# A change to a kernel

A Trainium2 kernel in raw Bass. Each change is traced through the code before it is run; then its result is given, and at the end why.

## The inputs

From the reference program:

~~~python
kernel_name = 'mk_vit_tower_cls_d2_tok_img768_r4_f303fc'
~~~

The reference program's inputs, by name, type and shape:

~~~text
x: float32 [64, 3, 84, 84]
cls_tok: float32 [1, 1, 192]
L0_tok_stem_w: float32 [96, 3, 4, 4]
L0_tok_stem_b: float32 [96]
L0_tok_bn1_g: float32 [96]
L0_tok_bn1_b: float32 [96]
L0_tok_bn1_m: float32 [96]
L0_tok_bn1_v: float32 [96]
L0_tok_off_w: float32 [32, 96, 4, 4]
L0_tok_off_b: float32 [32]
L0_tok_dcn_w: float32 [192, 96, 4, 4]
L0_tok_dcn_b: float32 [192]
L0_tok_bn2_g: float32 [192]
L0_tok_bn2_b: float32 [192]
L0_tok_bn2_m: float32 [192]
L0_tok_bn2_v: float32 [192]
L0_attn_qkv_weight: float32 [576, 192]
L0_attn_proj_weight: float32 [192, 192]
L0_ffn_w1: float32 [768, 192]
L0_ffn_b1: float32 [768]
L0_ffn_alpha_w1: float32 [768]
L0_ffn_alpha_a1: float32 [192]
L0_ffn_w2: float32 [192, 768]
L0_ffn_b2: float32 [192]
L0_ffn_alpha_w2: float32 [192]
L0_ffn_alpha_a2: float32 [768]
L1_attn_qkv_w: float32 [576, 192]
L1_attn_qkv_b: float32 [576]
L1_attn_out_w: float32 [192, 192]
L1_attn_out_b: float32 [192]
L1_attn_rel_pos_emb: float32 [33, 16]
L1_ffn_Ws: float32 [192, 8]
L1_ffn_bs: float32 [8]
L1_ffn_W1: float32 [8, 192, 768]
L1_ffn_b1: float32 [8, 768]
L1_ffn_W2: float32 [8, 768, 192]
L1_ffn_b2: float32 [8, 192]
~~~

## The kernel

This version passes the check below. Parts that the changes do not touch are left out, as marked.

~~~python
import numpy as np
import concourse.bass as bass
from concourse import mybir
from contextlib import ExitStack
F32 = mybir.dt.float32
BF16 = mybir.dt.bfloat16
U32 = mybir.dt.uint32
I32 = mybir.dt.int32
ALU = mybir.AluOpType
ACT = mybir.ActivationFunctionType
AX = mybir.AxisListType
B, CIN, IMG = 64, 3, 84
# ... lines 13 to 16 left out
POS = G2 * G2
TOK = POS + 1
TAPS = KP * KP
C1, D = 96, 192
IPT = 4
NT = B // IPT
TT = IPT * TOK
TP = IPT * POS
# ... lines 25 to 27 left out
H, DH = 12, 16
KC = 96
FF, FM = 768, 6
E = 8
NREL, MAXREL = 2 * TOK - 1, 16
NS = (B * TOK + E * 127) // 128
EPS = 1e-5
SLOPE = 0.01
MAGIC = 12582912.0
def view(ap, dims, off=0, whole=False):
    return bass.AP(ap.tensor, ap.offset + off, ([] if whole else [list(ap.ap[0])]) + [list(d) for d in dims])
def build(nc, io, out, debug_stage=None):
    ctx = ExitStack()
    with ctx:
        def sb(name, shape, dt=F32, scope=ctx):
            return scope.enter_context(nc.sbuf_tensor(name, shape, dt))
        def sem(name):
            return ctx.enter_context(nc.semaphore(name))
        psum = ctx.enter_context(nc.psum_tensor("psum", [128, 8, 512], F32))
        bank = [psum[:, i, :] for i in range(8)]
        ident = sb("ident", [128, 128])
        eps = sb("eps", [128, D])
        mhalf = sb("mhalf", [128, D])
        h = sb("h", [TT, NT, D])
# ... lines 52 to 59 stand in the diff
        s1 = sb("s1", [128, FM])
        fb1 = sb("fb1", [128, FM])
# ... lines 62 to 72 left out
        tick = sb("tick", [1, 1])
# ... lines 74 to 115 left out
        blk = ExitStack()
        a2 = lambda name, shape, dt=F32: [sb(f"{name}{u}", shape, dt, scope=blk) for u in range(2)]
        stat = a2("stat", [TT, 6])
        mv = a2("mv", [TT, 2])
# ... lines 120 to 136 stand in the diff
        smax = a2("smax", [TT, H])
        prob = a2("prob", [TT, H, TOK])
# ... lines 139 to 144 stand in the diff
        bmask = sb("bmask", [TT, 2 * H, IPT], scope=blk)
        xq = a2("xq", [TT, D], BF16)
        xqT = sb("xqT", [KC, 2, IPT * TT], BF16, scope=blk)
        gel = a2("gel", [128, IPT * TT])
        hq = view(qkx[0][:].bitcast(BF16), [[IPT * TT, FM], [1, IPT * TT]])
        f2 = osb
        blk.close()
# ... lines 152 to 207 left out
        dcn_ready = sem("dcn_ready")
        dleak_ready = sem("dleak_ready")
# ... lines 210 to 218 stand in the diff
                 "mxn_ready lg_ready lmax_ready lsh_ready lex_ready lsum_ready cand_ready candm_ready cmax_ready pmax_ready "
                 "hot_ready rk_ready rank_ready cnt_ready plan slot_ready owner_ready zero_in scat_done "
                 "hout xgT_tr xgT_evac hid_ready hgel_ready hT_tr hTa_evac hTb_evac y_ready y_evac gath_done").split()
        S = {k: sem(k) for k in names}
        qr_out = [sem(f"qr_out{u}") for u in range(2)]
        rel_in = [sem(f"rel_in{u}") for u in range(2)]
        xg_in = [sem(f"xg_in{u}") for u in range(2)]
        y_out = [sem(f"y_out{u}") for u in range(2)]
        TG = IPT + TAPS
# ... lines 228 to 233 stand in the diff
                 (wstem, "stem_rows"), (woff, "off_w"), (wdcn, "dcn_w")]
        NPAR = len(small) + 2 + IPT
        weights = [(wqkv[0], "qkv0"), (wqkv[1], "qkv1"), (wproj[0], "proj0"), (wproj[1], "proj1"), (mask, "mask"),
                   (sel, "sel"), (fb1, "f_b1"), (fb2, "f_b2"), (tri, "tri"), (rev, "rev"), (upto, "upto"),
# ... lines 238 to 242 left out
        NL = len(late) + 2
# ... lines 244 to 247 left out
        def bcast(name, dst):
            src = io[name]
            if src.shape[0] == 1 and dst.shape[0] > 1:
                n = int(np.prod(src.shape))
# ... lines 252 to 257 stand in the diff
                eng.dma_start(xcol[u][64 * r + 1:64 * r + 49, :, :], io["xcol"][bass.ds(t, 1), r, :, :, :]).then_inc(x_in[u], 16)
        @block.sync
        def _(sp):
            load_x(sp, 0, 0)
            for dst, name in small:
                src = io[name]
                if name == "off_b":
                    src = bass.AP(src.tensor, src.offset, [[0, TP], [1, 2 * TAPS]])
                sp.dma_start(dst[:], src).then_inc(par_in, 16)
# ... lines 267 to 288 left out
            for dst, name in late:
                sp.dma_start(dst[:], bcast(name, dst)).then_inc(S["attn_par"], 16)
            for u in range(2):
                sp.dma_start(ke[u][:, :, TOK:], io["rel_emb"]).then_inc(S["attn_par"], 16)
            for dst, name in ((w1, "e_w1"), (w2, "e_w2"), (eb2, "e_b2")):
                sp.dma_start(dst[:], io[name]).then_inc(S["moe_in"], 16)
            with sp.Fori(0, NT - 1, 2) as t0:
                for u in range(2):
                    t = t0 + u
# ... lines 298 to 305 stand in the diff
                                     view(scr[bass.ds(t, 1), :], [[H * NREL - 1, TOK], [NREL, H], [1, TOK]],
                                          i * TOK * H * NREL + TOK - 1, whole=True)).then_inc(rel_in[u], 16)
# ... lines 308 to 310 left out
            with sp.Fori(0, NS - 3, 2) as j0:
# ... lines 312 to 325 left out
        def _(pool):
# ... lines 327 to 347 left out
            def ln_root(i, t, u, mvt, rst):
                n = i * NT + t + 1
                pool.wait_ge(S["ln_stat"], n)
                g.tensor_tensor(rst[u][:], mvt[u][:, 1:2], eps[:TT, 0:1], ALU.add).then_inc(S["ln_eps"], 1)
                pool.wait_ge(S["ln_eps"], n)
                g.tensor_tensor(rst[u][:], rst[u][:], mhalf[:TT, 0:1], ALU.pow).then_inc(S["ln_rstd"], 1)
# ... lines 354 to 359 left out
            def attention(l):
                with pool.Fori(0, NT - 1, 2) as t0:
                    for u in range(2):
                        ln_root(2 * l, t0 + u, u, mv, rstd)
                    if l == 0:
                        for u in range(2):
                            n = t0 + u + 1
                            pool.wait_ge(S["hv_ready"], n)
                            g.tensor_tensor(hvar[u][:], hvar[u][:], epsdh[:], ALU.add).then_inc(S["hv_eps"], 1)
                            pool.wait_ge(S["hv_eps"], n)
                            g.tensor_tensor(hvar[u][:], hvar[u][:], mhalf[:TT, 0:2 * H], ALU.pow).then_inc(S["hrstd_ready"], 1)
                            pool.wait_ge(S["hrstd_ready"], n)
                            g.tensor_tensor(qmask[u][:], view(hvar[u][:], [[1, 2 * H], [0, IPT]]),
                                            view(maskdh[:], [[0, 2 * H], [1, IPT]]), ALU.mult).then_inc(S["qmask_ready"], 1)
                    for u in range(2):
                        n = l * NT + t0 + u + 1
                        if l == 0:
                            pool.wait_ge(S["qmask_ready"], n)
                        pool.wait_ge(S["cen_ready"], n)
# ... lines 379 to 393 stand in the diff
                g.memset(xgT[u][KC:KC + 1, :, :], 1.0).then_inc(S["ms_small"], 1)
            pool.wait_ge(S["ms_small"], 10)
            with pool.Fori(0, NT - 1, 2) as t0:
                for u in range(2):
                    ln_root(3, t0 + u, u, mmv, mrstd)
# ... lines 399 to 410 left out
        def _(pe):
            mm = nc.tensor.matmul
# ... lines 413 to 502 left out
            with pe.Fori(1, NT - 1, 2) as t:
# ... lines 504 to 506 left out
            tr = nc.tensor.transpose
# ... lines 508 to 580 stand in the diff
                for i in range(IPT):
# ... lines 582 to 589 left out
                for k in range(FM):
                    if k >= 4:
                        pe.wait_ge(S["gel_ready"], FM * c4 + k - 3)
                    for c in range(2):
                        m = mm(bank[2 + k % 4][:, 0:IPT * TT], wq1[:, c, 128 * k:128 * k + 128], xqT[:, c, :], start=(c == 0), stop=(c == 1))
                    m.then_inc(S["fh_ready"], 1)
                pe.wait_ge(S["hq_ready"], FM * c4 + FM)
                for i in range(IPT):
                    if i >= 2:
                        pe.wait_ge(S["f2_scaled"], IPT * c4 + i - 1)
# ... lines 600 to 607 stand in the diff
                    pe.wait_ge(S["ln_norm"], 3 * NT + t0 + u + 1)
                    for c in range(2):
                        m = tr(bank[4 * u][:KC, c * TT:c * TT + TT], mx1[u][:, c * KC:c * KC + KC], ident[:TT, :TT])
                    m.then_inc(S["xT_tr"], 1)
                for u in range(2):
                    pe.wait_ge(S["xT_evac"], 2 * NT + t0 + u + 1)
# ... lines 614 to 652 left out
        def _(act):
            def front(t, u, first=False):
                for b in range(IPT):
# ... lines 656 to 658 left out
                    nc.scalar.activation(leak[b % 2][:], stem_ps[b % 2][:PK, 0:NK * C1], ACT.Copy,
                                         scale=SLOPE).then_inc(leak_ready, 1)
# ... lines 661 to 673 left out
            def tile(t, u, nxt):
# ... lines 675 to 679 left out
                nc.scalar.activation(dleak[:], dcn_ps, ACT.Copy, scale=SLOPE).then_inc(dleak_ready, 1)
# ... lines 681 to 684 left out
            with act.Fori(1, NT - 1, 2) as t:
                for u in (1, 0):
                    tile(t + (1 - u), u, True)
# ... lines 688 to 733 stand in the diff
                    act.wait_ge(S["xqT_tr"], IPT * c4 + i + 1)
                    copy(xqT[:, :, i * TT:(i + 1) * TT], view(bank[i % 2][:KC, :].bitcast(BF16), [[TT, 2], [1, TT]])).then_inc(S["xqT_evac"], 1)
                for k in range(FM):
                    act.wait_ge(S["fh_ready"], FM * c4 + k + 1)
                    if k >= 2:
# ... lines 739 to 745 stand in the diff
                    copy(mxT[u][0:KC, :, :], bank[4 * u][:KC, 0:2 * TT]).then_inc(S["xT_evac"], 1)
                for u in range(2):
                    act.wait_ge(S["lsh_ready"], t0 + u + 1)
                    nc.scalar.activation(lex[u][:], lsh[u][:], ACT.Exp).then_inc(S["lex_ready"], 1)
            with act.Fori(0, NS - 1, 2) as j0:
                for u in range(2):
                    act.wait_ge(S["xgT_tr"], j0 + u + 1)
                    copy(xgT[u][0:KC, :, :], bank[4 * u][:KC, 0:256]).then_inc(S["xgT_evac"], 1)
# ... lines 754 to 760 left out
        def _(dve):
            v = nc.vector
            def root(x, y, w, eps_, done, n, each=1):
                def step(ins):
                    nonlocal n
                    ins.then_inc(done, 1)
                    n = n + 1
                    dve.wait_ge(done, n)
                step(v.tensor_scalar(x, x, eps_, None, ALU.add))
                step(v.tensor_scalar(y.bitcast(I32), x.bitcast(I32), -0.5, float(0x5f3759df), ALU.mult, ALU.add))
                for _ in range(3):
                    step(v.scalar_tensor_tensor(w, y, -0.5, y, ALU.mult, ALU.mult))
                    step(v.tensor_tensor(w, w, x, ALU.mult))
                    step(v.scalar_tensor_tensor(y, w, 1.5, y, ALU.add, ALU.mult))
                return n
# ... lines 776 to 866 left out
            def mean(t0, i, x_sem, stt, mvt):
                for u in range(2):
                    dve.wait_ge(x_sem, t0 + u + 1 + (NT if i == 3 else 0))
                    v.bn_stats(stt[u][:], h[:, bass.ds(t0 + u, 1), :]).then_inc(S["ln_raw"], 1)
                dve.wait_ge(S["ln_raw"], i * NT + t0 + 2)
                v.memset(tick[:], 0.0)
                for u in range(2):
                    v.bn_aggr(mvt[u][:], stt[u][:]).then_inc(S["ln_stat"], 1)
            def norm(t, i, u, mvt, rst, dst):
# ... lines 876 to 943 stand in the diff
                    if u == 0:
                        mean(t, 1, S["hattn_ready"], stat, mv)
                    norm(t, 1, u, mv, rstd, xn[u][:])
                    dve.wait_ge(S["ln_norm"], NT + t + 1)
                    v.tensor_scalar(xn[u][:], xn[u][:], ram[:TT, 0:1], -8.0, ALU.mult, ALU.max).then_inc(S["fq1"], 1)
                    dve.wait_ge(S["fq1"], t + 1)
                    v.tensor_scalar(xn[u][:], xn[u][:], 7.0, MAGIC, ALU.min, ALU.add).then_inc(S["fq2"], 1)
# ... lines 951 to 954 left out
                for k in range(FM):
# ... lines 956 to 963 left out
                    v.tensor_scalar(hq[:, k, :], gk[:], -MAGIC, None, ALU.add).then_inc(S["hq_ready"], 1)
                for i in range(IPT):
                    u, t = i % 2, IPT * c4 + i
                    ht = h[:, bass.ds(t, 1), :]
                    dve.wait_ge(S["f2_ready"], t + 1)
                    v.tensor_tensor(f2[u][:], bank[u][:TT, 0:D], row2[:], ALU.mult).then_inc(S["f2_scaled"], 1)
                    dve.wait_ge(S["f2_scaled"], t + 1)
# ... lines 971 to 977 stand in the diff
                for u in range(2):
                    norm(t0 + u, 3, u, mmv, mrstd, mx1[u][:])
                for u in range(2):
                    t = t0 + u
                    dve.wait_ge(S["ln_norm"], 3 * NT + t + 1)
                    v.tensor_copy(mxn[:, bass.ds(t, 1), :], mx1[u][:]).then_inc(S["mxn_ready"], 1)
# ... lines 984 to 1051 left out
def kernel(**a):
# ... lines 1053 to 1077 left out
    def rows(w, b=None):
# ... lines 1079 to 1114 left out
    for k, v in arr.items():
        v = np.ascontiguousarray(v)
        feed[f"in_{k}"] = v
        io[k] = nc.dram_tensor(f"in_{k}", v.shape, mb.dt.from_np(v.dtype), kind="ExternalInput").ap()
# ... lines 1119 to 1122 left out
~~~

## The check

Each version is built for the chip and then run in the instruction-level simulator with its race detector on. The run must end, and the outputs must be finite and agree with the reference within bounds. A version can fail by a data race, a semaphore race, a deadlock, NaN or inf, wrong values, a read of memory that it has not written, or a refusal by the build. The simulator fills memory that was never written with NaN and refuses most reads of bytes that still belong to an earlier tile. The race detector takes semaphore waits and drains, with what follows from them, as order. Queue order serves between TensorE's matmuls and transposes, except in the row-tile case below; on another engine it does not order a compute instruction's write after an earlier compute instruction's read, whatever the distance. It also counts as data races, when nothing orders them, two engines on one PSUM bank and 32-partition quadrant, reads included; two matmuls from different row tiles of one tiling mode into one bank and quadrant; and two Pool instructions in which different Q7 cores both read or both write the same 16 partitions, the cores being counted from each operand's start partition. A wait on an engine's compute instruction covers its earlier compute instructions. Most reads of SBUF or PSUM bytes last written under another tensor's name are refused, padding included.

## Change 1, to the kernel above

~~~diff
--- before.py
+++ after.py
@@ -52,8 +52,6 @@
         wqkv = [sb(f"wqkv{l}", [KC + 1, 2, 3 * D]) for l in range(2)]
         wproj = [sb(f"wproj{l}", [KC + 1, 2, D]) for l in range(2)]
         mask = sb("mask", [TT, IPT])
-        epsdh = sb("epsdh", [TT, 2 * H])
-        maskdh = sb("maskdh", [TT, IPT])
         sel = sb("sel", [TT, TOK])
         wq1 = sb("wq1", [KC, 2, FF], BF16)
         wq2 = sb("wq2", [128, FM, D], BF16)
@@ -120,17 +118,19 @@
         rstd = a2("rstd", [TT, 1])
         xn = a2("xn", [TT, D])
         xT = a2("xT", [KC + 1, 2, TT])
-        hsum = a2("hsum", [TT, 2 * H])
-        hmean = a2("hmean", [TT, 2 * H])
         hvar = a2("hvar", [TT, 2 * H])
-        cen = a2("cen", [TT, 2 * H, DH])
-        qmask = a2("qmask", [TT, 2 * H, IPT])
+        hroot = a2("hroot", [TT, 2 * H])
+        hwork = a2("hwork", [TT, 2 * H])
+        wmean = sb("wmean", [KC + 1, 2, 2 * H], scope=blk)
+        kcp = a2("kcp", [TT, D])
         qkx = a2("qkx", [128, 2, H, IPT, DH])
         qx = [qkx[u][:TT, 0] for u in range(2)]
         kx = [qkx[u][:TT, 1] for u in range(2)]
+        qkp = [view(qkx[u][:TT], [[32, 2 * H], [1, 32]]) for u in range(2)]
         qT = a2("qT", [128, H // 2, TT])
         ke = a2("ke", [128, H // 2, TOK + NREL])
-        vsb = a2("vsb", [TT, D])
+        vaug = a2("vaug", [TT, H, DH + 1])
+        vz = a2("vz", [TT, 2, H // 2, KC])
         se = a2("se", [TT, 2, H // 2 * (TOK + NREL)])
         rel = a2("rel", [TT, H, TOK])
         sc = a2("sc", [TT, H, TOK])
@@ -139,6 +139,7 @@
         rsum = a2("rsum", [TT, H])
         pmask = a2("pmask", [TT, H, IPT])
         px = a2("px", [TT, H, TT])
+        pT0 = px
         pT = [view(qkx[u][:TT], [[TT, H], [1, TT]]) for u in range(2)]
         osb = a2("osb", [TT, D])
         oT = a2("oT", [KC + 1, 2, TT])
@@ -210,9 +211,9 @@
         dmax_ready = sem("dmax_ready")
         h0_ready = sem("h0_ready")
         out_done = sem("out_done")
-        names = ("quant_in maskdh_ready wt_in moe_in ms_small attn_par quant_pool quant_dve ln_raw ln_stat ln_eps ln_rstd ln_norm xT_tr xT_evac "
-                 "qkv_ready v_evac hs_ready hm_ready cen_ready sq_ready hv_ready hv_eps hrstd_ready qmask_ready "
-                 "qx_ready kx_ready qT_tr kT_ready qT_evac ke_evac s_ready se_ready sr_ready smax_ready sc_ready "
+        names = ("quant_in kcp_ready ke_ready blk_const hr_ready exp1_ready wc wt_in moe_in ms_small attn_par quant_pool quant_dve ln_raw ln_stat ln_eps ln_rstd ln_norm xT_tr xT_evac "
+                 "qkv_ready v_evac sq_ready hv_ready "
+                 "qx_ready kx_ready qT_tr kT_ready qT_evac s_ready se_ready sr_ready smax_ready sc_ready "
                  "exp_ready rs_ready rr_ready pmask_ready px_ready pT_tr pT_evac o_ready o_evac oT_tr oT_evac "
                  "proj_ready hattn_ready "
                  "fq1 fq2 fq3 xqT_tr xqT_evac fh_ready gel_ready fc_done hq_ready f2_ready f2_scaled f2_sum hffn_ready "
@@ -228,6 +229,8 @@
         stem_ps = [bank[2], bank[3]]
         samp_ps = [bank[4], bank[5]]
         off_ps = bank[6][:2 * TAPS, 0:TP]
+        qk_ps, v_ps, xT_ps = bank[1][:TT, 0:2 * D], bank[2][:TT, 0:D], bank[2][:KC, D:D + 2 * TT]
+        proj0_ps, proj1_ps = bank[0][:TT, 312:312 + D], bank[3][:TT, 0:D]
         offT_ps = bank[6][:TP, 128:128 + 2 * TAPS]
         dcn_ps = bank[7][:TT, 0:D]
         small = [(ident, "ident"), (iota21, "iota21"), (base, "base"), (off_bias, "off_b"), (notcls, "notcls"),
@@ -252,6 +255,14 @@
                 return bass.AP(src.tensor, 0, [[0, dst.shape[0]], [1, n]])
             return src
         FINAL = NT
+        def has(t):
+            return not isinstance(t, int) or t < NT
+        def pipelined(eng, body):
+            with eng.Fori(0, NT - 5, 2) as t0:
+                for u in range(2):
+                    body(t0 + u, u)
+            for t in range(NT - 4, NT):
+                body(t, t % 2)
         block = ctx.enter_context(nc.Block())
         def load_x(eng, t, u):
             for r in range(2):
@@ -298,8 +309,6 @@
                     sp.wait_ge(S["se_ready"], t + 1)
                     sp.dma_start(view(scr[bass.ds(t, 1), :], [[H * NREL, TT], [NREL, H], [1, NREL]], whole=True),
                                  view(se[u][:], [[TOK + NREL, H], [1, NREL]], TOK)).then_inc(qr_out[u], 16)
-                for u in range(2):
-                    t = t0 + u
                     sp.wait_ge(qr_out[u], 8 * t0 + 16)
                     for i in range(IPT):
                         sp.dma_start(rel[u][TOK * i:TOK * i + TOK, :, :],
@@ -379,15 +388,29 @@
                         m = (bmask if l else qmask[u])
                         g.tensor_tensor(kx[u], view(cen[u][:, H, :], [[DH, H], [0, IPT], [1, DH]]),
                                         view(m[:, H, :], [[IPT, H], [1, IPT], [0, DH]]), ALU.mult).then_inc(S["kx_ready"], 1)
-            g.memset(epsdh[:], DH * EPS).then_inc(S["maskdh_ready"], 1)
-            g.tensor_scalar(maskdh[:], mask[:], DH ** 0.5, None, ALU.mult).then_inc(S["maskdh_ready"], 1)
-            pool.wait_ge(S["maskdh_ready"], 2)
-            pool.wait_ge(S["attn_par"], 16 * NL)
-            attention(0)
+            for t in range(3):
+                ln_root(0, t, t % 2, mv, rstd)
+            def roots0(t, u):
+                if has(t + 3):
+                    ln_root(0, t + 3, 1 - u, mv, rstd)
+            pipelined(pool, roots0)
             with pool.Fori(0, NT - IPT + 1, IPT) as t0:
                 for i in range(IPT):
                     ln_root(1, t0 + i, i % 2, mv, rstd)
-            attention(1)
+            def spread_keys(t, u):
+                pool.wait_ge(S["kcp_ready"], t + 1)
+                g.tensor_tensor(kx[u], view(kcp[u][:], [[DH, H], [0, IPT], [1, DH]]),
+                                view(bmask[:], [[IPT, H], [1, IPT], [0, DH]]), ALU.mult).then_inc(S["kx_ready"], 1)
+            for t in range(3):
+                ln_root(2, t, t % 2, mv, rstd)
+                if t < 2:
+                    spread_keys(t, t)
+            def roots1(t, u):
+                if has(t + 2):
+                    spread_keys(t + 2, u)
+                if has(t + 3):
+                    ln_root(2, t + 3, 1 - u, mv, rstd)
+            pipelined(pool, roots1)
             pool.wait_ge(S["hattn_ready"], 2 * NT)
             for u in range(2):
                 g.memset(mxT[u][KC:KC + 1, :, :], 1.0).then_inc(S["ms_small"], 1)
@@ -508,73 +531,75 @@
             W = TOK + NREL
             pe.wait_ge(S["wt_in"], 16 * NW)
             pe.wait_ge(S["ms_small"], 6)
-            def attention(l):
-                with pe.Fori(0, NT - 1, 2) as t0:
-                    w = W if l else TOK
-                    for u in range(2):
-                        n, b0 = l * NT + t0 + u + 1, bank[4 * u]
-                        pe.wait_ge(S["ln_norm"], 2 * l * NT + t0 + u + 1)
-                        for c in range(2):
-                            m = tr(b0[:KC, c * TT:c * TT + TT], xn[u][:, c * KC:c * KC + KC], ident[:TT, :TT])
-                        m.then_inc(S["xT_tr"], 1)
-                    for u in range(2):
-                        n, b1, b2 = l * NT + t0 + u + 1, bank[4 * u + 1], bank[4 * u + 2]
-                        pe.wait_ge(S["xT_evac"], n)
-                        for c in range(2):
-                            mm(b1[:TT, 0:2 * D], xT[u][0:KC + c, c, :], wqkv[l][0:KC + c, c, 0:2 * D], start=(c == 0), stop=(c == 1))
-                        for c in range(2):
-                            m = mm(b2[:TT, 0:D], xT[u][0:KC + c, c, :], wqkv[l][0:KC + c, c, 2 * D:3 * D], start=(c == 0), stop=(c == 1))
-                        m.then_inc(S["qkv_ready"], 1)
-                    for u in range(2):
-                        n, b0, b2, b3 = l * NT + t0 + u + 1, bank[4 * u], bank[4 * u + 2], bank[4 * u + 3]
-                        pe.wait_ge(S["qx_ready"], n)
-                        for p in range(H // 2):
-                            m = tr((b3 if p > 2 else b0)[:, (p % 3) * TT:(p % 3 + 1) * TT],
-                                   view(qx[u][:, 2 * p, :, :], [[1, 128]]), ident[:TT, :TT])
-                        m.then_inc(S["qT_tr"], 1)
-                        pe.wait_ge(S["kx_ready"], n)
-                        pe.wait_ge(S["v_evac"], n)
-                        for p in range(H // 2):
-                            m = mm(b2[:, 256 + p * TOK:256 + (p + 1) * TOK], view(kx[u][:, 2 * p, :, :], [[1, 128]]), sel[:],
-                                   start=True, stop=True)
-                        m.then_inc(S["kT_ready"], 1)
-                    for u in range(2):
-                        n = l * NT + t0 + u + 1
-                        pe.wait_ge(S["qT_evac"], n)
-                        pe.wait_ge(S["ke_evac"], n)
-                        for p in range(H // 2):
-                            for r in range(2):
-                                m = mm(bank[4 * u + 1 + r][:TT, p * w:(p + 1) * w], qT[u][64 * r:64 * r + 64, p, :],
-                                       ke[u][64 * r:64 * r + 64, p, 0:w], start=True, stop=True)
-                        m.then_inc(S["s_ready"], 1)
-                    for u in range(2):
-                        n = l * NT + t0 + u + 1
-                        pe.wait_ge(S["px_ready"], n)
-                        for k in range(H):
-                            dst = bank[4 * u + (0, 3, 1)[k // 4]]
-                            m = tr(dst[:TT, (k % 4) * TT:(k % 4 + 1) * TT], px[u][:, k, :], ident[:TT, :TT])
-                        m.then_inc(S["pT_tr"], 1)
-                    for u in range(2):
-                        n = l * NT + t0 + u + 1
-                        pe.wait_ge(S["pT_evac"], n)
-                        for k in range(H):
-                            hd = 2 * (k % 6) + k // 6
-                            m = mm(bank[4 * u + 2][:TT, hd * DH:(hd + 1) * DH], pT[u][:, k, :], vsb[u][:, hd * DH:(hd + 1) * DH],
-                                   start=True, stop=True)
-                        m.then_inc(S["o_ready"], 1)
-                    for u in range(2):
-                        n = l * NT + t0 + u + 1
-                        pe.wait_ge(S["o_evac"], n)
-                        for c in range(2):
-                            m = tr(bank[4 * u][:KC, c * TT:c * TT + TT], osb[u][:, c * KC:c * KC + KC], ident[:TT, :TT])
-                        m.then_inc(S["oT_tr"], 1)
-                    for u in range(2):
-                        n = l * NT + t0 + u + 1
-                        pe.wait_ge(S["oT_evac"], n)
-                        for c in range(2):
-                            m = mm(bank[4 * u + 3][:TT, 0:D], oT[u][0:KC + c, c, :], wproj[l][0:KC + c, c, :], start=(c == 0), stop=(c == 1))
-                        m.then_inc(S["proj_ready"], 1)
-            attention(0)
+            def turn_tokens(l, t, u):
+                pe.wait_ge(S["ln_norm"], 2 * l * NT + t + 1)
+                for c in range(2):
+                    m = tr(xT_ps[:, c * TT:(c + 1) * TT], xn[u][:, c * KC:(c + 1) * KC], ident[:TT, :TT])
+                m.then_inc(S["xT_tr"], 1)
+            def qkv(l, t, u, first=False):
+                n = l * NT + t
+                pe.wait_ge(S["xT_evac"], n + 1)
+                if not first:
+                    pe.wait_ge(S["qx_ready"], n)
+                    pe.wait_ge(S["v_evac"], n)
+                    if l and not (isinstance(t, int) and t == 0):
+                        pe.wait_ge(S["kcp_ready"], t)
+                for c in range(2):
+                    mm(qk_ps, xT[u][0:KC + c, c, :], wqkv[l][0:KC + c, c, 0:2 * D], start=(c == 0), stop=(c == 1))
+                for c in range(2):
+                    m = mm(v_ps, xT[u][0:KC + c, c, :], wqkv[l][0:KC + c, c, 2 * D:3 * D], start=(c == 0), stop=(c == 1))
+                m.then_inc(S["qkv_ready"], 1)
+            def project(l, t, u, dst):
+                pe.wait_ge(S["oT_evac"], l * NT + t + 1)
+                for c in range(2):
+                    m = mm(dst, oT[u][0:KC + c, c, :], wproj[l][0:KC + c, c, :], start=(c == 0), stop=(c == 1))
+                m.then_inc(S["proj_ready"], 1)
+            def turn_qk0(t, u):
+                pe.wait_ge(S["qx_ready"], t + 1)
+                for c in range(3):
+                    tr(bank[3][:, c * TT:(c + 1) * TT], view(qkp[u][:, 4 * c, :], [[1, 128]]), ident[:TT, :TT])
+                    m = tr(bank[0][:, c * TT:(c + 1) * TT], view(qkp[u][:, H + 4 * c, :], [[1, 128]]), ident[:TT, :TT])
+                m.then_inc(S["qT_tr"], 1)
+            def scores0(t, u):
+                pe.wait_ge(S["qT_evac"], t + 1)
+                if not (isinstance(t, int) and t == 0):
+                    pe.wait_ge(S["exp_ready"], t)
+                for c in range(3):
+                    for j in range(4):
+                        rows = slice(32 * j, 32 * j + DH + IPT)
+                        m = mm(bank[4 + j][:TT, c * TT:(c + 1) * TT], qT[u][rows, 3 + c, :], qT[u][rows, c, :], start=True, stop=True)
+                m.then_inc(S["s_ready"], 1)
+            def values0(t, u):
+                pe.wait_ge(S["exp_ready"], t + 1)
+                pe.wait_ge(S["v_evac"], t + 1)
+                for j in range(4):
+                    for c in range(3):
+                        m = mm(bank[4 + j][:TT, 320 + c * (DH + 1):320 + (c + 1) * (DH + 1)], pT0[u][:, 3 * j + c, :],
+                               vaug[u][:, 4 * c + j, :], start=True, stop=True)
+                m.then_inc(S["o_ready"], 1)
+            def turn_out0(t, u):
+                pe.wait_ge(S["o_evac"], t + 1)
+                for c in range(2):
+                    m = tr(xT_ps[:, c * TT:(c + 1) * TT], osb[u][:, c * KC:(c + 1) * KC], ident[:TT, :TT])
+                m.then_inc(S["oT_tr"], 1)
+            def tile0(t, u):
+                if has(t + 1):
+                    turn_qk0(t + 1, 1 - u)
+                if has(t + 2):
+                    turn_tokens(0, t + 2, u)
+                    qkv(0, t + 2, u)
+                values0(t, u)
+                if has(t + 1):
+                    scores0(t + 1, 1 - u)
+                turn_out0(t, u)
+                project(0, t, u, proj0_ps)
+            pe.wait_ge(S["blk_const"], 1)
+            for t in range(2):
+                turn_tokens(0, t, t)
+                qkv(0, t, t, first=(t == 0))
+            turn_qk0(0, 0)
+            scores0(0, 0)
+            pipelined(pe, tile0)
             pe.wait_ge(S["quant_pool"], 8)
             pe.wait_ge(S["quant_dve"], 9)
             with pe.Fori(0, NT // IPT) as c4:
@@ -600,8 +625,65 @@
                     for k in range(FM):
                         m = mm(bank[i % 2][:TT, 0:D], hq[:, k, i * TT:(i + 1) * TT], wq2[:, k, :], start=(k == 0), stop=(k == FM - 1))
                     m.then_inc(S["f2_ready"], 1)
+            def turn_qk1(t, u):
+                n = NT + t + 1
+                pe.wait_ge(S["qx_ready"], n)
+                for p in range(H // 2):
+                    m = tr(bank[4 + p // 3][:, (p % 3) * TT:(p % 3 + 1) * TT], view(qx[u][:, 2 * p, :, :], [[1, 128]]), ident[:TT, :TT])
+                m.then_inc(S["qT_tr"], 1)
+                pe.wait_ge(S["kx_ready"], t + 1)
+                if not (isinstance(t, int) and t == 0):
+                    pe.wait_ge(S["se_ready"], t)
+                for p in range(H // 2):
+                    m = tr(bank[6 + p // 3][:, (p % 3) * TT:(p % 3 + 1) * TT], view(kx[u][:, 2 * p, :, :], [[1, 128]]), ident[:TT, :TT])
+                m.then_inc(S["kT_ready"], 1)
+            def scores1(t, u):
+                pe.wait_ge(S["qT_evac"], NT + t + 1)
+                pe.wait_ge(S["ke_ready"], t + 1)
+                for p in range(H // 2):
+                    for r in range(2):
+                        m = mm(bank[6 + r][:TT, p * W:(p + 1) * W], qT[u][64 * r:64 * r + 64, p, :],
+                               ke[u][64 * r:64 * r + 64, p, :], start=True, stop=True)
+                m.then_inc(S["s_ready"], 1)
+            def turn_probs(t, u):
+                pe.wait_ge(S["px_ready"], t + 1)
+                if not (isinstance(t, int) and t == 0):
+                    pe.wait_ge(S["hattn_ready"], NT + t)
+                for q in range(3):
+                    if q == 2:
+                        pe.wait_ge(S["pT_evac"], 3 * t + 1)
+                    for k in range(4 * q, 4 * q + 4):
+                        m = tr(bank[(3, 0, 3)[q]][:TT, (k % 4) * TT:(k % 4 + 1) * TT], px[u][:, k, :], ident[:TT, :TT])
+                    m.then_inc(S["pT_tr"], 1)
+            def values1(t, u):
+                pe.wait_ge(S["pT_evac"], 3 * t + 3)
+                pe.wait_ge(S["v_evac"], NT + t + 1)
+                for half in range(2):
+                    for i in range(6):
+                        hd = 6 * half + i
+                        k = 6 * (hd % 2) + hd // 2
+                        m = mm(bank[0][:KC, half * TT:(half + 1) * TT], vz[u][:, half, i, :], pT[u][:, k, :],
+                               start=(i == 0), stop=(i == 5))
+                m.then_inc(S["oT_tr"], 1)
+            def tile1(t, u):
+                if has(t + 1):
+                    turn_qk1(t + 1, 1 - u)
+                if has(t + 2):
+                    turn_tokens(1, t + 2, u)
+                    qkv(1, t + 2, u)
+                if has(t + 1):
+                    scores1(t + 1, 1 - u)
+                turn_probs(t, u)
+                values1(t, u)
+                project(1, t, u, proj1_ps)
             pe.wait_ge(S["attn_par"], 16 * NL)
-            attention(1)
+            pe.wait_ge(S["blk_const"], 2)
+            for t in range(2):
+                turn_tokens(1, t, t)
+                qkv(1, t, t)
+            turn_qk1(0, 0)
+            scores1(0, 0)
+            pipelined(pe, tile1)
             pe.wait_ge(S["ms_small"], 10)
             with pe.Fori(0, NT - 1, 2) as t0:
                 for u in range(2):
@@ -688,46 +770,43 @@
             tile(NT - 1, 1, False)
             def copy(dst, src):
                 return nc.scalar.activation(dst, src, ACT.Copy)
-            def attention(l):
-                with act.Fori(0, NT - 1, 2) as t0:
-                    for u in range(2):
-                        act.wait_ge(S["xT_tr"], l * NT + t0 + u + 1)
-                        copy(xT[u][0:KC, :, :], bank[4 * u][:KC, 0:2 * TT]).then_inc(S["xT_evac"], 1)
-                    for u in range(2):
-                        n = l * NT + t0 + u + 1
-                        act.wait_ge(S["qkv_ready"], n)
-                        if l:
-                            copy(cen[u][:], bank[4 * u + 1][:TT, 0:2 * D]).then_inc(S["cen_ready"], 1)
-                        copy(vsb[u][:], bank[4 * u + 2][:TT, 0:D]).then_inc(S["v_evac"], 1)
-                        if not l:
-                            act.wait_ge(S["cen_ready"], n)
-                            nc.scalar.activation(view(px[u][:], [[1, 2 * D]]), cen[u][:], ACT.Square).then_inc(S["sq_ready"], 1)
-                    for u in range(2):
-                        n = l * NT + t0 + u + 1
-                        act.wait_ge(S["qT_tr"], n)
-                        copy(qT[u][:, 0:3, :], bank[4 * u][:, 0:3 * TT])
-                        copy(qT[u][:, 3:6, :], bank[4 * u + 3][:, 0:3 * TT]).then_inc(S["qT_evac"], 1)
-                        act.wait_ge(S["kT_ready"], n)
-                        copy(ke[u][:, :, 0:TOK], view(bank[4 * u + 2][:, 256:], [[TOK, H // 2], [1, TOK]])).then_inc(S["ke_evac"], 1)
-                    if l:
-                        for u in range(2):
-                            act.wait_ge(S["s_ready"], NT + t0 + u + 1)
-                            copy(se[u][:], psum[:TT, 4 * u + 1:4 * u + 3, 0:H // 2 * (TOK + NREL)]).then_inc(S["se_ready"], 1)
-                    for u in range(2):
-                        act.wait_ge(S["sc_ready"], l * NT + t0 + u + 1)
-                        nc.scalar.activation(prob[u][:], sc[u][:], ACT.Exp, scale=DH ** -0.5).then_inc(S["exp_ready"], 1)
-                    for u in range(2):
-                        act.wait_ge(S["pT_tr"], l * NT + t0 + u + 1)
-                        for q in range(3):
-                            m = copy(pT[u][:, 4 * q:4 * q + 4, :], bank[4 * u + (0, 3, 1)[q]][:TT, 0:4 * TT])
-                        m.then_inc(S["pT_evac"], 1)
-                    for u in range(2):
-                        act.wait_ge(S["o_ready"], l * NT + t0 + u + 1)
-                        copy(osb[u][:], bank[4 * u + 2][:TT, 0:D]).then_inc(S["o_evac"], 1)
-                    for u in range(2):
-                        act.wait_ge(S["oT_tr"], l * NT + t0 + u + 1)
-                        copy(oT[u][0:KC, :, :], bank[4 * u][:KC, 0:2 * TT]).then_inc(S["oT_evac"], 1)
-            attention(0)
+            def tokens_out(l, t, u):
+                act.wait_ge(S["xT_tr"], l * NT + t + 1)
+                copy(xT[u][0:KC, :, :], xT_ps).then_inc(S["xT_evac"], 1)
+            def squares(t, u):
+                act.wait_ge(S["qkv_ready"], t + 1)
+                nc.scalar.activation(view(se[u][:], [[1, 2 * D]]), qk_ps, ACT.Square).then_inc(S["sq_ready"], 1)
+            def values_out0(t, u):
+                act.wait_ge(S["qkv_ready"], t + 1)
+                copy(vaug[u][:, :, 0:DH], view(v_ps, [[DH, H], [1, DH]])).then_inc(S["v_evac"], 1)
+            def qk_out0(t, u):
+                act.wait_ge(S["qT_tr"], t + 1)
+                copy(qT[u][:, 0:3, :], bank[3][:, 0:3 * TT])
+                copy(qT[u][:, 3:6, :], bank[0][:, 0:3 * TT]).then_inc(S["qT_evac"], 1)
+            def exp0(t, u):
+                act.wait_ge(S["s_ready"], t + 1)
+                nc.scalar.activation(view(pT0[u][:], [[3 * TT, 4], [1, 3 * TT]]), view(bank[4][:TT, :], [[512, 4], [1, 3 * TT]]), ACT.Exp,
+                                     scale=DH ** 0.5).then_inc(S["exp_ready"], 1)
+            def tile0(t, u):
+                if has(t + 1):
+                    qk_out0(t + 1, 1 - u)
+                if has(t + 2):
+                    tokens_out(0, t + 2, u)
+                    squares(t + 2, u)
+                    act.wait_ge(S["o_ready"], t + 1)
+                    values_out0(t + 2, u)
+                if has(t + 1):
+                    exp0(t + 1, 1 - u)
+                act.wait_ge(S["oT_tr"], t + 1)
+                copy(oT[u][0:KC, :, :], xT_ps).then_inc(S["oT_evac"], 1)
+            act.wait_ge(S["blk_const"], 1)
+            for t in range(2):
+                tokens_out(0, t, t)
+                squares(t, t)
+                values_out0(t, t)
+            qk_out0(0, 0)
+            exp0(0, 0)
+            pipelined(act, tile0)
             act.wait_ge(S["quant_dve"], 9)
             with act.Fori(0, NT // IPT) as c4:
                 for i in range(IPT):
@@ -739,7 +818,45 @@
                         act.wait_ge(S["hq_ready"], FM * c4 + k - 1)
                     nc.scalar.activation(gel[k % 2][:], bank[2 + k % 4][:, 0:IPT * TT], ACT.Gelu, bias=fb1[:, k:k + 1],
                                          scale=s1[:, k:k + 1]).then_inc(S["gel_ready"], 1)
-            attention(1)
+            def keys_out(t, u):
+                act.wait_ge(S["qkv_ready"], NT + t + 1)
+                copy(kcp[u][:], qk_ps[:, D:2 * D]).then_inc(S["kcp_ready"], 1)
+            def values_out1(t, u):
+                act.wait_ge(S["qkv_ready"], NT + t + 1)
+                for half in range(2):
+                    m = copy(view(vz[u][:, half, 0, :], [[KC + DH, 6], [1, DH]]), view(v_ps[:, half * KC:], [[DH, 6], [1, DH]]))
+                m.then_inc(S["v_evac"], 1)
+            def queries_out(t, u):
+                act.wait_ge(S["qT_tr"], NT + t + 1)
+                copy(view(qT[u][:], [[3 * TT, 2], [1, 3 * TT]]), view(bank[4], [[512, 2], [1, 3 * TT]])).then_inc(S["qT_evac"], 1)
+            def scores_out(t, u):
+                act.wait_ge(S["s_ready"], NT + t + 1)
+                copy(se[u][:], psum[:TT, 6:8, 0:H // 2 * (TOK + NREL)]).then_inc(S["se_ready"], 1)
+            def tile1(t, u):
+                if has(t + 1):
+                    queries_out(t + 1, 1 - u)
+                if has(t + 2):
+                    tokens_out(1, t + 2, u)
+                    keys_out(t + 2, u)
+                if has(t + 1):
+                    scores_out(t + 1, 1 - u)
+                act.wait_ge(S["sc_ready"], t + 1)
+                nc.scalar.activation(prob[u][:], sc[u][:], ACT.Exp, scale=DH ** -0.5).then_inc(S["exp1_ready"], 1)
+                for q in range(3):
+                    act.wait_ge(S["pT_tr"], 3 * t + q + 1)
+                    copy(pT[u][:, 4 * q:4 * q + 4, :], bank[(3, 0, 3)[q]][:TT, 0:4 * TT]).then_inc(S["pT_evac"], 1)
+                act.wait_ge(S["oT_tr"], NT + t + 1)
+                copy(oT[u][0:KC, :, :], bank[0][:KC, 0:2 * TT]).then_inc(S["oT_evac"], 1)
+                if has(t + 2):
+                    values_out1(t + 2, u)
+            act.wait_ge(S["blk_const"], 2)
+            for t in range(2):
+                tokens_out(1, t, t)
+                keys_out(t, t)
+                values_out1(t, t)
+            queries_out(0, 0)
+            scores_out(0, 0)
+            pipelined(act, tile1)
             with act.Fori(0, NT - 1, 2) as t0:
                 for u in range(2):
                     act.wait_ge(S["xT_tr"], 2 * NT + t0 + u + 1)
@@ -876,68 +993,66 @@
                 dve.wait_ge(S["ln_rstd"], i * NT + t + 1)
                 v.tensor_scalar(dst, h[:, bass.ds(t, 1), :], mvt[u][:, 0:1], rst[u][:, 0:1],
                                 ALU.subtract, ALU.mult).then_inc(S["ln_norm"], 1)
+            def ln(l, t, u):
+                i = 2 * l
+                dve.wait_ge(S["hffn_ready"] if l else h0_ready, t + 1)
+                v.bn_stats(stat[u][:], h[:, bass.ds(t, 1), :]).then_inc(S["ln_raw"], 1)
+                dve.wait_ge(S["ln_raw"], i * NT + t + 1)
+                v.memset(tick[:], 0.0)
+                v.bn_aggr(mv[u][:], stat[u][:]).then_inc(S["ln_stat"], 1)
+            def residual(l, t, src):
+                dve.wait_ge(S["proj_ready"], l * NT + t + 1)
+                v.tensor_tensor(h[:, bass.ds(t, 1), :], h[:, bass.ds(t, 1), :], src, ALU.add).then_inc(S["hattn_ready"], 1)
             dve.wait_ge(S["attn_par"], 16 * NL)
             dve.wait_ge(S["wt_in"], 16 * NW)
-            def attention(l):
-                W = TOK + NREL
-                with dve.Fori(0, NT - 1, 2) as t0:
-                    mean(t0, 2 * l, S["hffn_ready"] if l else h0_ready, stat, mv)
-                    for u in range(2):
-                        norm(t0 + u, 2 * l, u, mv, rstd, xn[u][:])
-                    if l == 0:
-                        for u in range(2):
-                            n = t0 + u + 1
-                            qk = view(bank[4 * u + 1][:TT, :], [[DH, 2 * H], [1, DH]])
-                            dve.wait_ge(S["qkv_ready"], n)
-                            v.tensor_reduce(hsum[u][:], qk, AX.X, ALU.add).then_inc(S["hs_ready"], 1)
-                            dve.wait_ge(S["hs_ready"], n)
-                            v.tensor_scalar(hmean[u][:], hsum[u][:], 1.0 / DH, None, ALU.mult).then_inc(S["hm_ready"], 1)
-                            dve.wait_ge(S["hm_ready"], n)
-                            v.tensor_tensor(cen[u][:], qk, view(hmean[u][:], [[1, 2 * H], [0, DH]]),
-                                            ALU.subtract).then_inc(S["cen_ready"], 1)
-                        for u in range(2):
-                            dve.wait_ge(S["sq_ready"], t0 + u + 1)
-                            v.tensor_reduce(hvar[u][:], view(px[u][:], [[DH, 2 * H], [1, DH]]), AX.X, ALU.add).then_inc(S["hv_ready"], 1)
-                    for u in range(2):
-                        n = l * NT + t0 + u + 1
-                        dve.wait_ge(S["cen_ready"], n)
-                        if l == 0:
-                            dve.wait_ge(S["qmask_ready"], n)
-                        v.tensor_tensor(qx[u], view(cen[u][:], [[DH, H], [0, IPT], [1, DH]]),
-                                        view((bmask if l else qmask[u])[:], [[IPT, H], [1, IPT], [0, DH]]), ALU.mult).then_inc(S["qx_ready"], 1)
-                    for u in range(2):
-                        n = l * NT + t0 + u + 1
-                        if l == 0:
-                            dve.wait_ge(S["s_ready"], n)
-                            src = view(psum[:TT, 4 * u + 1, :], [[512, 2], [TOK, H // 2], [1, TOK]])
-                        else:
-                            dve.wait_ge(S["se_ready"], t0 + u + 1)
-                            dve.wait_ge(rel_in[u], 32 * t0 + 64)
-                            v.tensor_tensor(sc[u][:], view(se[u][:], [[W, H], [1, TOK]]), rel[u][:], ALU.add).then_inc(S["sr_ready"], 1)
-                            dve.wait_ge(S["sr_ready"], t0 + u + 1)
-                            src = view(sc[u][:], [[6 * TOK, 2], [TOK, H // 2], [1, TOK]])
-                        v.tensor_reduce(smax[u][:], src, AX.X, ALU.max).then_inc(S["smax_ready"], 1)
-                        dve.wait_ge(S["smax_ready"], n)
-                        v.tensor_tensor(view(sc[u][:], [[6 * TOK, 2], [TOK, H // 2], [1, TOK]]), src,
-                                        view(smax[u][:], [[6, 2], [1, 6], [0, TOK]]), ALU.subtract).then_inc(S["sc_ready"], 1)
-                    for u in range(2):
-                        n = l * NT + t0 + u + 1
-                        dve.wait_ge(S["exp_ready"], n)
-                        v.tensor_reduce(rsum[u][:], prob[u][:], AX.X, ALU.add).then_inc(S["rs_ready"], 1)
-                        dve.wait_ge(S["rs_ready"], n)
-                        v.reciprocal(rsum[u][:], rsum[u][:]).then_inc(S["rr_ready"], 1)
-                        dve.wait_ge(S["rr_ready"], n)
-                        v.tensor_tensor(pmask[u][:], view(rsum[u][:], [[1, H], [0, IPT]]), view(mask[:], [[0, H], [1, IPT]]),
-                                        ALU.mult).then_inc(S["pmask_ready"], 1)
-                        dve.wait_ge(S["pmask_ready"], n)
-                        v.tensor_tensor(view(px[u][:], [[TT, H], [TOK, IPT], [1, TOK]]), view(prob[u][:], [[TOK, H], [0, IPT], [1, TOK]]),
-                                        view(pmask[u][:], [[IPT, H], [1, IPT], [0, TOK]]), ALU.mult).then_inc(S["px_ready"], 1)
-                    for u in range(2):
-                        t = t0 + u
-                        dve.wait_ge(S["proj_ready"], l * NT + t + 1)
-                        v.tensor_tensor(h[:, bass.ds(t, 1), :], h[:, bass.ds(t, 1), :], bank[4 * u + 3][:TT, 0:D],
-                                        ALU.add).then_inc(S["hattn_ready"], 1)
-            attention(0)
+            wc = S["wc"]
+            wq_ = view(wqkv[0][:], [[3 * D, 2], [DH, 2 * H], [1, DH]])
+            v.tensor_reduce(wmean[:], wq_, AX.X, ALU.add).then_inc(wc, 1)
+            for u in range(2):
+                v.memset(qkx[u][:], 0.0).then_inc(wc, 1)
+                v.memset(vaug[u][:], 1.0).then_inc(wc, 1)
+            dve.wait_ge(wc, 5)
+            v.tensor_scalar(wmean[:], wmean[:], 1.0 / DH, None, ALU.mult).then_inc(wc, 1)
+            for u in range(2):
+                v.tensor_scalar(view(qkp[u][:, 0, DH:], [[32, H], [1, IPT]]), view(mask[:], [[0, H], [1, IPT]]), -1.0, 64.0,
+                                ALU.add, ALU.mult).then_inc(wc, 1)
+                v.tensor_copy(view(qkp[u][:, H, DH:], [[32, H], [1, IPT]]), view(mask[:], [[0, H], [1, IPT]])).then_inc(wc, 1)
+            dve.wait_ge(wc, 10)
+            v.tensor_tensor(wq_, wq_, view(wmean[:], [[2 * H, 2], [1, 2 * H], [0, DH]]), ALU.subtract).then_inc(S["blk_const"], 1)
+            def head_norm(t, u):
+                n = root(hvar[u][:], hroot[u][:], hwork[u][:], DH * EPS, S["hr_ready"], 11 * t)
+                v.tensor_tensor(qkp[u][:, :, 0:DH], view(qk_ps, [[DH, 2 * H], [1, DH]]), view(hroot[u][:], [[1, 2 * H], [0, DH]]),
+                                ALU.mult).then_inc(S["qx_ready"], 1)
+            def head_squares(t, u):
+                dve.wait_ge(S["sq_ready"], t + 1)
+                v.tensor_reduce(hvar[u][:], view(se[u][:], [[DH, 2 * H], [1, DH]]), AX.X, ALU.add).then_inc(S["hv_ready"], 1)
+                dve.wait_ge(S["hv_ready"], t + 1)
+            def tile0(t, u):
+                if has(t + 2):
+                    head_squares(t + 2, u)
+                dve.wait_ge(S["o_ready"], t + 1)
+                o = view(bank[4][:TT, 320:], [[DH + 1, 3], [512, 4], [1, DH]])
+                v.reciprocal(view(rsum[u][:], [[4, 3], [1, 4]]), view(bank[4][:TT, 320 + DH:], [[DH + 1, 3], [512, 4]])).then_inc(S["rr_ready"], 1)
+                dve.wait_ge(S["rr_ready"], t + 1)
+                v.tensor_tensor(view(osb[u][:], [[4 * DH, 3], [DH, 4], [1, DH]]), o, view(rsum[u][:], [[4, 3], [1, 4], [0, DH]]),
+                                ALU.mult).then_inc(S["o_evac"], 1)
+                if has(t + 2):
+                    head_norm(t + 2, u)
+                if has(t + 3):
+                    ln(0, t + 3, 1 - u)
+                residual(0, t, proj0_ps)
+                if has(t + 3):
+                    norm(t + 3, 0, 1 - u, mv, rstd, xn[1 - u][:])
+            for t in range(2):
+                ln(0, t, t)
+                norm(t, 0, t, mv, rstd, xn[t][:])
+            for t in range(2):
+                head_squares(t, t)
+                head_norm(t, t)
+                if t == 0:
+                    ln(0, 2, 0)
+                    norm(2, 0, 0, mv, rstd, xn[0][:])
+            pipelined(dve, tile0)
             with dve.Fori(0, NT // IPT) as c4:
                 for i in range(IPT):
                     u, t = i % 2, IPT * c4 + i
@@ -971,7 +1086,63 @@
                     v.tensor_tensor(f2[u][:], f2[u][:], ht, ALU.add).then_inc(S["f2_sum"], 1)
                     dve.wait_ge(S["f2_sum"], t + 1)
                     v.tensor_tensor(ht, f2[u][:], fb2[:], ALU.add).then_inc(S["hffn_ready"], 1)
-            attention(1)
+            for u in range(2):
+                v.memset(vz[u][:], 0.0).then_inc(wc, 1)
+            dve.wait_ge(wc, 12)
+            v.memset(tick[:], 0.0).then_inc(S["blk_const"], 1)
+            def spread_queries(t, u):
+                dve.wait_ge(S["qkv_ready"], NT + t + 1)
+                v.tensor_tensor(qx[u], view(qk_ps, [[DH, H], [0, IPT], [1, DH]]),
+                                view(bmask[:], [[IPT, H], [1, IPT], [0, DH]]), ALU.mult).then_inc(S["qx_ready"], 1)
+            def keys(t, u):
+                dve.wait_ge(S["kT_ready"], t + 1)
+                for half in range(2):
+                    m = v.tensor_reduce(ke[u][:, 3 * half:3 * half + 3, 0:TOK],
+                                        view(bank[6 + half], [[TT, 3], [1, TOK], [TOK, IPT]]), AX.X, ALU.add)
+                m.then_inc(S["ke_ready"], 1)
+            def shifted(t, u):
+                dve.wait_ge(S["se_ready"], t + 1)
+                dve.wait_ge(rel_in[u], 32 * (t - u) + 64)
+                v.tensor_tensor(sc[u][:], view(se[u][:], [[TOK + NREL, H], [1, TOK]]), rel[u][:], ALU.add).then_inc(S["sr_ready"], 1)
+                dve.wait_ge(S["sr_ready"], t + 1)
+                v.tensor_reduce(smax[u][:], sc[u][:], AX.X, ALU.max).then_inc(S["smax_ready"], 1)
+                dve.wait_ge(S["smax_ready"], t + 1)
+                v.tensor_tensor(sc[u][:], sc[u][:], view(smax[u][:], [[1, H], [0, TOK]]), ALU.subtract).then_inc(S["sc_ready"], 1)
+            def probabilities(t, u):
+                dve.wait_ge(S["exp1_ready"], t + 1)
+                v.tensor_reduce(rsum[u][:], prob[u][:], AX.X, ALU.add).then_inc(S["rs_ready"], 1)
+                dve.wait_ge(S["rs_ready"], t + 1)
+                v.reciprocal(rsum[u][:], rsum[u][:]).then_inc(S["rr_ready"], 1)
+                dve.wait_ge(S["rr_ready"], NT + t + 1)
+                v.tensor_tensor(pmask[u][:], view(rsum[u][:], [[1, H], [0, IPT]]), view(mask[:], [[0, H], [1, IPT]]),
+                                ALU.mult).then_inc(S["pmask_ready"], 1)
+                dve.wait_ge(S["pmask_ready"], t + 1)
+                v.tensor_tensor(view(px[u][:], [[TT, H], [TOK, IPT], [1, TOK]]), view(prob[u][:], [[TOK, H], [0, IPT], [1, TOK]]),
+                                view(pmask[u][:], [[IPT, H], [1, IPT], [0, TOK]]), ALU.mult).then_inc(S["px_ready"], 1)
+            def tile1(t, u):
+                if has(t + 1):
+                    keys(t + 1, 1 - u)
+                probabilities(t, u)
+                if has(t + 3):
+                    ln(1, t + 3, 1 - u)
+                if has(t + 2):
+                    spread_queries(t + 2, u)
+                if has(t + 3):
+                    norm(t + 3, 2, 1 - u, mv, rstd, xn[1 - u][:])
+                residual(1, t, proj1_ps)
+                if has(t + 1):
+                    shifted(t + 1, 1 - u)
+            for t in range(2):
+                ln(1, t, t)
+                norm(t, 2, t, mv, rstd, xn[t][:])
+            for t in range(2):
+                spread_queries(t, t)
+                if t == 0:
+                    ln(1, 2, 0)
+                    norm(2, 2, 0, mv, rstd, xn[0][:])
+            keys(0, 0)
+            shifted(0, 0)
+            pipelined(dve, tile1)
             v.memset(cnt[1][:], 0.0).then_inc(S["cnt_ready"], 1)
             with dve.Fori(0, NT - 1, 2) as t0:
                 mean(t0, 3, S["hattn_ready"], mstat, mmv)
~~~

### Trace

1. Hunks, in order.
   - `epsdh` and `maskdh` go.
   - The head tiles are replaced: `hroot`, `hwork`, `wmean`, `kcp`, `vaug`, `vz` and the view `qkp` arrive, while `hsum`, `hmean`, `cen`, `qmask` and `vsb` leave.
   - `pT0 = px` is added. `pT` stays a view of `qkx`.
   - The semaphore names change.
   - Named PSUM regions are added in banks 0 to 3.
   - The helpers `has` and `pipelined` are added.
   - SP loses an inner loop split.
   - Pool does layer-norm roots and `spread_keys`.
   - PE, ACT and DVE get software-pipelined `tile0` and `tile1`.

2. Sizes. `proj0_ps` starts at column 312, beside three transposes of TT columns in bank 0, which fits TT = 104 and TOK = 26. Then NT = 16, W = 77 and 6·77 = 462 columns. `xT_ps` ends at 192 + 208 = 400 and `proj0_ps` at 504. All fit 512.
   The block tiles gain about 7 KiB net, of which `vz` is 9216 bytes. The total cannot be formed from the printed lines.

3. `pipelined`: `Fori(0, NT - 5, 2)` gives t0 = 0, 2, ..., 10, so tiles 0 to 11. The Python loop then gives 12 to 15. `has(t + 3)` is always true for a register and reaches at most 14 in the loop. Every tile is covered once.

4. Layer 0 set-up. `wc` counts one reduce and four memsets, so 5. Then come one scaling and four mask columns, so 10. Both waits match. `blk_const` reaches 1 after the weights are centred, and PE waits on it. The mask columns of `qkp` give (mask−1)·64 times mask: 0 within an image and −64 across images. The scale `DH ** 0.5` makes that exp(−256), which is 0. The root is of the sum of squares plus `DH * EPS`, so 16·(1/4) = 4 is the right scale. The values look right.

5. Does the head norm count hold? `root` does 2 + 3·3 = 11 steps, against `11 * t`. It holds. `hvar` is reduced from `se` after `sq_ready`, and ACT writes all 384 columns of `se` that are read.

6. Bank 1 in layer 0. PE writes `qk_ps`. ACT squares it, then DVE reads it in `head_norm`, after `sq_ready` through `head_squares`. The next `qkv` waits `qx_ready` n, which follows both. Closed.

7. Bank 2 holds `v_ps` and `xT_ps`. `turn_tokens(0, t + 2)` follows `project(t - 1)` on PE, which waited `oT_evac`. ACT's copy into `oT` follows `values_out0(t + 1)` in ACT order, and a wait on an instruction covers the earlier ones. `qkv` waits `xT_evac` before it writes `v_ps`. `turn_out0` writes bank 2 after `o_evac` t+1. Its ACT neighbour is `values_out0(t + 2)`, which reads `v_ps` once `o_ready` t+1 is met. PE's `turn_out0(t)` waits only `o_evac`, which DVE gives after the same `o_ready`.
   Is the `v_ps` read ordered before that write? `scores0(t + 1)` waits `exp_ready` t and `qT_evac` t+2, both earlier on ACT than `values_out0(t + 2)`. Nothing printed orders them, so ACT reading bank 2 and PE writing bank 2 is a possible conflict.

8. Banks 4 to 7 in layer 0. `scores0` writes columns 0:312 of bank 4+j, one 32-row tile per bank, so row tiles do not share a bank. `values0(t)` writes columns 320 to 371 of the same four banks and raises `o_ready`. On DVE, `tile0(t)` then reads them:
   `v.reciprocal(..., view(bank[4][:TT, 320 + DH:], [[DH + 1, 3], [512, 4]]))`
   and the multiply that raises `o_evac`. Does PE hold off until `o_evac`? On PE the next call after `values0(t, u)` is `scores0(t + 1, 1 - u)`.

9. Its waits, for t = 0: `qT_evac` ≥ 2 and `exp_ready` ≥ 1. `qT_evac` 2 comes from ACT's `qk_out0(1)`, the first thing in ACT's `tile0(0)`. That depends on `qT_tr` 2, then on `qx_ready` 2, which DVE raised in its prologue. `exp_ready` 1 was already met before `values0(0)`. Neither follows DVE's read of the values.
   So PE starts matmuls into `bank[4 + j][:TT, ...]` directly after `values0(0)`, while DVE's reciprocal, released by the same `values0(0)`, reads banks 4 to 7 on the same partitions. `o_evac` is waited for only in `turn_out0`, after `scores0`.

10. Could disjoint columns save it? The Trainium skill's PSUM page states that two engines in one bank and quadrant collide whatever the columns, and the hazard must be guarded by bank and quadrant. So 0:312 against 320:371 is no defence. ACT's `exp0(1)`, released by `s_ready` 2, may also read banks 4 to 7 during DVE's reads, again with no order. The same holds in a middle trip, t = 6: waits on `qT_evac` 8 and `exp_ready` 7, and no `o_evac` 7.

11. Layer 1 tile sharing. `pT[u]` is 12·104 = 1248 floats of `qkx[u]`, and `qx[u]` is floats 0 to 767 of the same tile. In DVE's `tile1(t)`, `spread_queries(t + 2, u)` writes `qx[u]` after `qkv_ready` NT+t+3 alone. In ACT's `tile1(t)` the copies write `pT[u]` for tile t, after `pT_tr`, and `values1(t)` reads them.
    For t = 0, u = 0: DVE writes tile 2's queries into `qkx[0]` while ACT writes tile 0's probabilities there. `qkv(1, 2)` precedes `turn_probs(0)` on PE, so the wait gives no order to the copies, and `turn_probs` waits no `qx_ready`. `spread_keys(2, 0)` on Pool has the same trouble on floats 768 to 1247. This is a write-write race with lost data.

12. Does something stop the run sooner? PE's prologue needs `xT_evac` 1, then `qx_ready` 1 from DVE, which needs `sq_ready` 1 from ACT: no cycle. In `tile0`, ACT's wait on `o_ready` t+1 needs `values0(t)`, which needs `exp_ready` t+1 and `v_evac` t+1, both earlier on ACT. DVE's `o_ready` wait follows `head_squares(t + 2)`, which PE's `qkv(t + 2)` feeds before `values0`. No deadlock is seen.
    Operands: Pool touches only SBUF (`kcp`, `bmask`, `kx`). Each DVE op takes one PSUM tensor. `vaug` is memset to 1.0 and `vz` to 0.0 before use. No refusal is seen.

13. Weighing. The first fault met is in layer 0, tile 0: PE's `scores0(1)` against DVE's read of `values0(0)` in banks 4 to 7, unordered on any schedule. The bank 2 question of step 7 stands beside it. The `pT` and `qx` overlap in layer 1 is a second certain race, and would also spoil values, but comes later. The forecast is a data race, a PSUM bank conflict first.

Verdict before the run: it fails with a data race (chance of passing: 4 in 100).

### Result

The version failed with a data race.

~~~text
PsumBankConflict: PSUM bank conflict (core 0): Activation READ(psum) and the earlier PE WRITE(psum) both use PSUM bank 2, partitions 0-31, and nothing orders them: the earlier instruction is PE instruction #2344 and engine Activation is only synchronized with PE instructions through #2342.
Prior Instruction I-1570 :  PE Matmult out=[dt.float32@psum_set+1320:[[4096, 96], [1, 104]]] in=[dt.float32@ident_set:[[128, 104], [1, 104]], dt.float32@xn1_set+96:[[192, 104], [1, 96]]] start_tensor_calc=True stop_tensor_calc=True is_transpose=True tile_size=(128, 128) tile_position=(0, 0)  update:S[xT_tr]++1
Current Instruction I-3074 : ACT Activation wait:S[qkv_ready]>=1 out=[dt.float32@vaug0_set:[[204, 104], [17, 12], [1, 16]]] in=[dt.float32@psum_set+1024:[[4096, 104], [1, 192]], 0, 1, 0] func=ActivationFunctionType.Copy  update:S[v_evac]++1
~~~

## Trying a fix

Current Instruction is ACT's `values_out0(0, 0)`, reading `v_ps` (bank 2) after `qkv_ready` 1. Prior Instruction is PE's `turn_tokens(0, 1)`: `psum` offset 1320 is column 296 of bank 2, #2344 against #2342 synchronized. Placing `v_ps` and `xT_ps` in bank 2 set it off; only `qkv` waits `v_evac`. Transposes must wait for the preceding value copy: `turn_tokens` in both layers, `turn_out0` for tile t+2, as step 7 suspected. The same missing order occurs elsewhere: `scores0` against `o_evac` (step 9); `turn_qk0` after `project`, against `residual` in bank 0; and `qx`, `kx` against `pT` (step 11). Waits at each reuse, plus `spread_queries` moved behind `residual`, keep the pipeline and add no tile.

~~~diff
--- before.py
+++ after.py
@@ -408,4 +408,5 @@
             def roots1(t, u):
                 if has(t + 2):
+                    pool.wait_ge(S["oT_tr"], NT + t + 1)
                     spread_keys(t + 2, u)
                 if has(t + 3):
@@ -534,4 +535,6 @@
             def turn_tokens(l, t, u):
                 pe.wait_ge(S["ln_norm"], 2 * l * NT + t + 1)
+                if not (l == 0 and isinstance(t, int) and t == 0):
+                    pe.wait_ge(S["v_evac"], l * NT + t)
                 for c in range(2):
                     m = tr(xT_ps[:, c * TT:(c + 1) * TT], xn[u][:, c * KC:(c + 1) * KC], ident[:TT, :TT])
@@ -565,4 +568,5 @@
                 if not (isinstance(t, int) and t == 0):
                     pe.wait_ge(S["exp_ready"], t)
+                    pe.wait_ge(S["o_evac"], t)
                 for c in range(3):
                     for j in range(4):
@@ -579,4 +583,6 @@
                 m.then_inc(S["o_ready"], 1)
             def turn_out0(t, u):
+                if has(t + 2):
+                    pe.wait_ge(S["v_evac"], t + 3)
                 pe.wait_ge(S["o_evac"], t + 1)
                 for c in range(2):
@@ -594,4 +600,5 @@
                 turn_out0(t, u)
                 project(0, t, u, proj0_ps)
+                pe.wait_ge(S["hattn_ready"], t + 1)
             pe.wait_ge(S["blk_const"], 1)
             for t in range(2):
@@ -1092,5 +1099,5 @@
             v.memset(tick[:], 0.0).then_inc(S["blk_const"], 1)
             def spread_queries(t, u):
-                dve.wait_ge(S["qkv_ready"], NT + t + 1)
+                dve.wait_ge(S["kcp_ready"], t + 1)
                 v.tensor_tensor(qx[u], view(qk_ps, [[DH, H], [0, IPT], [1, DH]]),
                                 view(bmask[:], [[IPT, H], [1, IPT], [0, DH]]), ALU.mult).then_inc(S["qx_ready"], 1)
@@ -1126,9 +1133,9 @@
                 if has(t + 3):
                     ln(1, t + 3, 1 - u)
-                if has(t + 2):
-                    spread_queries(t + 2, u)
                 if has(t + 3):
                     norm(t + 3, 2, 1 - u, mv, rstd, xn[1 - u][:])
                 residual(1, t, proj1_ps)
+                if has(t + 2):
+                    spread_queries(t + 2, u)
                 if has(t + 1):
                     shifted(t + 1, 1 - u)
~~~

Each reuse of banks 0, 1, 2 and 4 to 7 now follows its last reader, and `qx` and `kx` follow `values1`. The counts match: `v_evac` l·NT+t, `o_evac` t, `hattn_ready` t+1, `oT_tr` NT+t+1. The new waits look free of cycles: `values1(t)` needs neither `norm(t + 3)` nor the next key spread. No space is added. The remaining risk is a hidden fault in left-out lines or in values not yet compared; a pass is likelier than not. Chance of passing: 76 in 100.

The patched version passed the check.

The patch cures the fault: it orders each reuse behind its reader. The run confirms that it passes, not each hunk's need; it was not run on a chip. "only `qkv` waits `v_evac`" is false: `values0` and `values1` wait it too. Given up are, among others, PE's overlap with `residual` in layer 0 and of the next `spread_queries` and `spread_keys` with `values1`. The `exp_ready` wait in `scores0` was redundant before the patch too: `values0` waits for the same count just before it.

## Why change 1 failed

The deciding rule is in the check's text and the Trainium skill's PSUM page: two engines in one bank and quadrant conflict even at disjoint columns. In the kernel before the change, the transposes used `bank[4 * u]` and the values `bank[4 * u + 2]`. The PSUM page says that such an overlap raises an error and corrupts reads, so a chip is exposed to harm (not run).

The trace in hindsight. The forecast was right, but by a wrong first cause. Step 13, "The first fault met is in layer 0, tile 0", is false: the prologue's conflict comes earlier. Step 7 named the right bank and ACT copy but paired it with `turn_out0`, testing `turn_tokens` only at t + 2 and skipping the prologue. Its "`scores0(t + 1)` waits `exp_ready` t" is false: that call waits t + 1, as step 9 has it.

The faults of steps 7, 9 and 11 follow from the code but were not reported by a run. The patched version has none of them: `turn_out0` waits `v_evac`, `scores0` waits `o_evac`, and the next writes of `qx` and `kx` come after `values1`, `pT` staying a view of `qkx`. The trace missed more unordered pairs, among them `turn_tokens` against `values_out1` in bank 2 in layer 1, and `turn_qk0` against `residual` in bank 0.

To carry over. When a change places two regions used by different engines in one PSUM bank, check every write to either region, prologue calls included, for a wait on the other engine's last read of the bank.
